# A change to a kernel

A Trainium2 kernel in raw Bass. Each change is traced through the code before it is run; then its result is given, and at the end why.

## The inputs

From the reference program:

~~~python
kernel_name = 'mk_flamingo_gated_d1_seqx_r4_070a16'
~~~

The reference program's inputs, by name, type and shape:

~~~text
x: float32 [16, 112, 256]
ctx_1024: float32 [16, 375, 256]
mask_BxS2_if0: int32 [16, 375]
g_xattn: float32 [1]
g_ffn: float32 [1]
L0_xattn_Wq: float32 [256, 256]
L0_xattn_Wk: float32 [256, 256]
L0_xattn_Wv: float32 [256, 256]
L0_xattn_Wo: float32 [256, 256]
L0_xattn_bo: float32 [256]
L0_ffn_ln_w: float32 [256]
L0_ffn_ln_b: float32 [256]
L0_ffn_router_w: float32 [256, 8]
L0_ffn_gate_w: float32 [8, 256, 512]
L0_ffn_up_w: float32 [8, 256, 512]
L0_ffn_down_w: float32 [8, 512, 256]
L0_ffn_sh_gate: float32 [256, 512]
L0_ffn_sh_up: float32 [256, 512]
L0_ffn_sh_down: float32 [512, 256]
~~~

## The kernel

This version passes the check below. Parts that the changes do not touch are left out, as marked.

~~~python
from contextlib import ExitStack
import concourse.bass as bass
from concourse import mybir
F32 = mybir.dt.float32
F32R = mybir.dt.float32r
BF16 = mybir.dt.bfloat16
I32 = mybir.dt.int32
U32 = mybir.dt.uint32
ALU = mybir.AluOpType
ACT = mybir.ActivationFunctionType
AX = mybir.AxisListType
B, S, D = 16, 112, 256
NK = 375
H, HD = 16, 16
E, FF = 8, 512
EPS = 1e-5
P = 128
T = B * S
KC = D // P
FC = FF // P
KEY_CHUNKS = [(0, 128), (128, 128), (256, NK - 256)]
HH = H // 2
PARTS = 3
ROUNDED_PAIRS = [(0, 0), (0, 1), (1, 0)]
K_PARTS = [0, 1, 2, 0, 1, 0]
Q_PARTS = [0, 0, 0, 1, 1, 2]
NPAIR = len(K_PARTS)
ROWS = NPAIR * HD
SHIFT_ROWS = 2
STACK = ROWS + SHIFT_ROWS
VW = HD + 1
HQ = HH * S
NB = 4 * S // 32
G, GB = 4, 4
GT = GB * S
TILES = (T + E * (P - 1)) // P
SLOTS = 3
assert TILES % SLOTS == 0
XROW = D + 1
NOBODY = 1 << 20
def build(nc, x, ctx, g_xattn, g_ffn, Wq, Wk, Wv, Wo, bo, ln_w, ln_b, router_w, gate_w, up_w, down_w,
          sh_gate, sh_up, sh_down, out):
    stack = ExitStack()
    with stack:
        def sem(name):
            return stack.enter_context(nc.semaphore(name))
        def sb(name, shape, dt=F32, scope=stack):
            return scope.enter_context(nc.sbuf_tensor(name, shape, dt))
        def bank(name, n=1):
            return stack.enter_context(nc.psum_tensor(name, [P, n * 512], F32))
        def need(eng, s, count):
            if not (isinstance(count, int) and count <= 0):
                eng.wait_ge(s, count)
        k_dram = nc.dram_tensor("k_parts_dram", [B, 2, PARTS, HD, HH, NK], BF16).ap()
        q_dram = nc.dram_tensor("q_parts_dram", [2, NPAIR, HD, HH, T], BF16).ap()
        xs_dram = nc.dram_tensor("sorted_rows_dram", [TILES * P, XROW], F32).ap()
        resid_dram = nc.dram_tensor("resid_dram", [T, D], F32).ap()
# ... lines 58 to 76 left out
        negmax = sb("negmax", [S, H])
        mparts = sb("mparts", [S, H, SHIFT_ROWS], BF16)
        lower = sb("lower", [S, S])
        ones = sb("ones", [S, P])
        iota_e = sb("iota_e", [S, E])
        iota_t = sb("iota_t", [P, TILES])
        start_t = sb("start_t", [P, TILES])
        raw = ExitStack()
        wraw = sb("wraw", [P, 4, KC, D], scope=raw)
        woX = sb("woX", [P, KC, 4, 4, 2, HD], scope=raw)
        qr = [sb(f"qr{p}", [P, GT], scope=raw) for p in range(2)]
        raw.close()
        raw2 = ExitStack()
        sg_raw = sb("sg_raw", [P, KC, FF], scope=raw2)
        su_raw = sb("su_raw", [P, KC, FF], scope=raw2)
        rw_raw = sb("rw_raw", [P, KC, E], scope=raw2)
        raw2.close()
        sg_lo = sb("sg_lo", [P, KC, FF], F32R)
        su_lo = sb("su_lo", [P, KC, FF], F32R)
        rw_lo = sb("rw_lo", [P, KC, E], F32R)
        xn2 = sb("xn2", [S, GB, D])
        xf0 = sb("xf0", [S, GB, D])
        s1 = ExitStack()
        cin = [sb(f"cin{p}", [P, 3, D], scope=s1) for p in range(2)]
        ctxT = [sb(f"ctxT{p}", [P, 2, KC, NK + 1], F32R, scope=s1) for p in range(2)]
        kp = sb("kp", [P, 2, PARTS, NK], BF16, scope=s1)
        kr = sb("kr", [P, 2, NK], scope=s1)
        vst = [sb(f"vst{p}", [P, 3, H, VW], scope=s1) for p in range(2)]
        wkT = sb("wkT", [P, 2, KC, D], F32R, scope=s1)
        wvT = sb("wvT", [P, 2, KC, D], F32R, scope=s1)
        zrow = sb("zrow", [P, XROW], scope=s1)
        kst = [sb(f"kst{p}", [STACK, H * NK + 16], BF16, scope=s1) for p in range(2)]
        qst = [sb(f"qst{p}", [STACK, H * S], BF16, scope=s1) for p in range(2)]
        s0 = ExitStack()
        wqT = sb("wqT", [P, KC, D], scope=s0)
        xn = sb("xn", [S, GB, D], scope=s0)
        xnT = [sb(f"xnT{p}", [P, KC, GT], scope=s0) for p in range(2)]
        qp = [[sb(f"qp{p}{o}", [P, PARTS, GT], BF16, scope=s0) for o in range(2)] for p in range(2)]
        s0.close()
        pT = [sb(f"pT{hh}", [P, 3, HQ], scope=s1) for hh in range(2)]
        turned = sb("turned", [P, NB, 32], scope=s1)
        rec = sb("rec", [P, NB], scope=s1)
        scaled = sb("scaled", [P, NB, 32], scope=s1)
        att = sb("att", [P, 4 * S], scope=s1)
        s1.close()
        s2 = ExitStack()
        eg = sb("eg", [P, E, KC, FF], scope=s2)
        xe = sb("xe", [S, B, XROW], scope=s2)
        s3 = ExitStack()
        xf = [xf0, sb("xf1", [S, GB, D], scope=s3)]
        passed = sb("passed", [P, TILES * E], scope=s3)
        before = sb("before", [S, B + 1, E], scope=s3)
        rank = sb("rank", [S, B, E], scope=s3)
        sg_hi = sb("sg_hi", [P, KC, FF], F32R, scope=s3)
        su_hi = sb("su_hi", [P, KC, FF], F32R, scope=s3)
        rw_hi = sb("rw_hi", [P, KC, E], F32R, scope=s3)
        sg, su, rw = (sg_hi, sg_lo), (su_hi, su_lo), (rw_hi, rw_lo)
        xfT = [sb(f"xfT{p}", [P, 2, KC, GT], F32R, scope=s3) for p in range(2)]
        silu = [sb(f"silu{p}", [P, GT], scope=s3) for p in range(2)]
        hT = sb("hT", [P, FC, GT], scope=s3)
        lgT = sb("lgT", [E, GT], scope=s3)
        s3.close()
        tg_round = [sb(f"tg_round{p}", [P, KC * FF], F32R, scope=s2) for p in range(SLOTS)]
        tg_rest = sb("tg_rest", [P, KC * FF], F32R, scope=s2)
        tu = sb("tu", [P, 2, KC * FF], F32R, scope=s2)
        td = sb("td", [P, 2, FC * D], F32R, scope=s2)
        gact = sb("gact", [P, FF], scope=s2)
        hrow = sb("hrow", [P, FF], scope=s2)
        xsT = sb("xsT", [P, 2, KC * P], F32R, scope=s2)
        hrT = sb("hrT", [P, 2, FC * P], F32R, scope=s2)
        lg = sb("lg", [S, GB, E], scope=s2)
        top = sb("top", [S, GB], scope=s2)
        score = sb("score", [S, GB], scope=s2)
        eq = sb("eq", [S, GB, E], scope=s2)
        pick = sb("pick", [S, GB], scope=s2)
        hot = sb("hot", [S, B, E], scope=s2)
        tot = sb("tot", [P, E], scope=s2)
        tot_i = sb("tot_i", [P, E], I32, scope=s2)
        ntile = sb("ntile", [P, E], scope=s2)
        upto = sb("upto", [P, E], scope=s2)
        first_row = sb("first_row", [P, E], scope=s2)
        texp = sb("texp", [P, TILES], scope=s2)
        texp_i = sb("texp_i", [P, TILES], I32, scope=s2)
        pos = sb("pos", [S, B], scope=s2)
        pos_i = sb("pos_i", [S, B], U32, scope=s2)
        xs = [sb(f"xs{p}", [P, XROW], scope=s2) for p in range(SLOTS)]
        who = [sb(f"who{p}", [P, 1], U32, scope=s2) for p in range(SLOTS)]
        resid = [sb(f"resid{p}", [P, D], scope=s2) for p in range(SLOTS)]
        s2.close()
        pair = bank("pair", 2)
        single = [bank(f"single{n}") for n in range(2, 8)]
        b0, b1 = pair[:, 0:512], pair[:, 512:1024]
        b2, b3, b4, b5, b6, b7 = (s[:, :] for s in single)
        ident_z, ident_ok, identb_ok = sem("ident_z"), sem("ident_ok"), sem("identb_ok")
        fill_ok = sem("fill_ok")
        wk_in, wv_in = sem("wk_in"), sem("wv_in")
        w2_in = sem("w2_in")
        x_in, small_in, sh_in = sem("x_in"), sem("small_in"), sem("sh_in")
        exp_in = sem("exp_in")
        zero_out = sem("zero_out")
        ones_v, pad_ok, turn_base = sem("ones_v"), sem("pad_ok"), sem("turn_base")
        wox_ok = sem("wox_ok")
        wT_done, wT_ok, wlo_ok = sem("wT_done"), sem("wT_ok"), sem("wlo_ok")
        woT_done, woT_ok = sem("woT_done"), sem("woT_ok")
        st_ok = sem("st_ok")
        lnv = sem("lnv")
        rs_ok = sem("rs_ok")
        xn_ok, xt_done = sem("xn_ok"), sem("xt_done")
        xt_a, xt_v = sem("xt_a"), sem("xt_v")
        qmm, q1_ok, qr_ok, q2_ok, q3_ok = sem("qmm"), sem("q1_ok"), sem("qr_ok"), sem("q2_ok"), sem("q3_ok")
        q_out = [[sem(f"q_out{p}{o}") for o in range(2)] for p in range(2)]
        tanh_ok, tb_ok, xb_ok = sem("tanh_ok"), sem("tb_ok"), sem("xb_ok")
        cin_in = [sem(f"cin_in{p}") for p in range(2)]
        ct_done = sem("ct_done")
        ct_hi, ct_lo = sem("ct_hi"), sem("ct_lo")
        kmm, vmm = sem("kmm"), sem("vmm")
        k1_ok, kr_ok, k2_ok, k3_ok = sem("k1_ok"), sem("kr_ok"), sem("k2_ok"), sem("k3_ok")
        v_a, v_v = sem("v_a"), sem("v_v")
        k_out = [sem(f"k_out{o}") for o in range(2)]
        k_in = [[sem(f"k_in{p}{hh}") for hh in range(2)] for p in range(2)]
        ones_k = sem("ones_k")
        smax, red = sem("smax"), sem("red")
        mp1, mp_ok = sem("mp1"), sem("mp_ok")
        mt_done, mt_ok = sem("mt_done"), sem("mt_ok")
        sc_done, exp_ok, pv_done = sem("sc_done"), sem("exp_ok"), sem("pv_done")
        turned_ok, rec_ok, scaled_ok, att_ok = sem("turned_ok"), sem("rec_ok"), sem("scaled_ok"), sem("att_ok")
        wo_done, x2_ok = sem("wo_done"), sem("x2_ok")
        const_ok, s2_init, s2_fill = sem("const_ok"), sem("s2_init"), sem("s2_fill")
        xn2_ok, xf_ok, xfb_ok = sem("xn2_ok"), sem("xf_ok"), sem("xfb_ok")
        xn2_scaled, base_ok = sem("xn2_scaled"), sem("base_ok")
        sw_hi, sw_lo = sem("sw_hi"), sem("sw_lo")
        xft_done, xft_hi, xft_lo = sem("xft_done"), sem("xft_hi"), sem("xft_lo")
        lgT_done, lgT_ok, lg_done = sem("lgT_done"), sem("lgT_ok"), sem("lg_done")
        rt = sem("rt")
        tanh_top, score_ok, xe_ok = sem("tanh_top"), sem("score_ok"), sem("xe_ok")
        g_done, u_done, silu_ok, h_ok = sem("g_done"), sem("u_done"), sem("silu_ok"), sem("h_ok")
        dn_done, y_ok, resid_out = sem("dn_done"), sem("y_ok"), sem("resid_out")
        rank_done, rk = sem("rank_done"), sem("rk")
        scat = sem("scat")
        xs_in = [sem(f"xs_in{p}") for p in range(SLOTS)]
        who_ok = sem("who_ok")
        resid_in = [sem(f"resid_in{p}") for p in range(SLOTS)]
        xst_done, xst_hi, xst_lo = sem("xst_done"), sem("xst_hi"), sem("xst_lo")
        tg_hi, tg_lo, tu_hi, tu_lo = sem("tg_hi"), sem("tg_lo"), sem("tu_hi"), sem("tu_lo")
        td_hi, td_lo = sem("td_hi"), sem("td_lo")
        gt_done, ut_done, gact_ok, hrow_ok = sem("gt_done"), sem("ut_done"), sem("gact_ok"), sem("hrow_ok")
        ht_done, hrt_hi, hrt_lo = sem("ht_done"), sem("hrt_hi"), sem("hrt_lo")
        dt_done, orow_ok = sem("dt_done"), sem("orow_ok")
        out_done = [sem(f"out_done{p}") for p in range(SLOTS)]
        ROUTER_STEPS = 6 + GB
        RANK_STEPS = 19
        def stats(ve, first, cols=slice(0, B)):
            me, mo = st[:, cols, 1], st[:, cols, 4]
            ve_, vo = st[:, cols, 2], st[:, cols, 5]
            nc.vector.tensor_tensor(mean[:, cols], me, mo, ALU.add).then_inc(lnv, 1)
            nc.vector.tensor_tensor(tmp[:, cols], me, mo, ALU.subtract).then_inc(lnv, 1)
            nc.vector.tensor_tensor(var[:, cols], ve_, vo, ALU.add).then_inc(lnv, 1)
            ve.wait_ge(lnv, first + 3)
            nc.vector.tensor_scalar(mean[:, cols], mean[:, cols], 0.5, None, ALU.mult).then_inc(lnv, 1)
            nc.vector.tensor_tensor(tmp[:, cols], tmp[:, cols], tmp[:, cols], ALU.mult).then_inc(lnv, 1)
            nc.vector.tensor_scalar(var[:, cols], var[:, cols], 1.0 / D, None, ALU.mult).then_inc(lnv, 1)
            ve.wait_ge(lnv, first + 6)
            nc.vector.scalar_tensor_tensor(out=var[:, cols], in0=tmp[:, cols], scalar=0.25, in1=var[:, cols],
                                           op0=ALU.mult, op1=ALU.add).then_inc(lnv, 1)
        STATS_STEPS = 7
        block = stack.enter_context(nc.Block())
        def g_lead(g):
            return 0 if g + 2 == G else 1
        def exists(b):
            return not isinstance(b, int) or b < B
        @block.sync
        def _(sp):
            def load_ctx(b, p):
                src = ctx[bass.ds(b, 1)]
                sp.dma_start(cin[p][:, 0:2, :], src[:, 0:256, :].rearrange("a (c p) d -> p (a c) d", p=P))\
                    .then_inc(cin_in[p], 16)
                sp.dma_start(cin[p][0:NK - 256, 2, :], src[:, 256:NK, :].rearrange("a p d -> (a p) d"))\
                    .then_inc(cin_in[p], 16)
            def load_ctx_after(b, p):
                sp.wait_ge(ct_done, 2 * b - 2)
                load_ctx(b, p)
            def weight(dst, w):
                return sp.dma_start(dst, w.rearrange("(k p) d -> p k d", p=P))
# ... lines 260 to 270 left out
            def store_keys(b, o):
                sp.wait_ge(k3_ok, 2 * b + o + 1)
                sp.dma_start(k_dram[bass.ds(b, 1), o].rearrange("a t d e k -> (d e) (a t) k"), kp[:, o, :, :])\
                    .then_inc(k_out[o], 16)
# ... lines 275 to 286 left out
            def store_queries(g):
                for o in range(2):
                    sp.wait_ge(q3_ok, 2 * g + o + 1)
                    row = 0
                    for part, n in enumerate((3, 2, 1)):
                        sp.dma_start(q_dram[o, row:row + n, :, :, g * GT:(g + 1) * GT].rearrange("t d e q -> (d e) t q"),
                                     qp[g % 2][o][:, part:part + 1, :].broadcast_to([P, n, GT])).then_inc(q_out[g % 2][o], 16)
                        row += n
# ... lines 295 to 311 left out
            def batch(b, p):
                if exists(b + 2):
                    store_keys(b + 2, 0)
                    store_keys(b + 2, 1)
                    load_stack(b + 2, p, 0)
                    load_stack(b + 2, p, 1)
                if exists(b + 4):
                    load_ctx_after(b + 4, p)
            def expert(e):
                for dst, w in ((eu, up_w), (ed, down_w)):
                    sp.dma_start(dst[:, bass.ds(e, 1), :, :],
                                 w[bass.ds(e, 1)].rearrange("e (k p) f -> p e k f", p=P)).then_inc(exp_in, 16)
# ... lines 324 to 344 left out
            def load_rows(t, p):
                need(sp, xst_done, t - 2)
                need(sp, who_ok, t - 2)
                sp.dma_start(xs[p][:, :], xs_dram[bass.ds(t * P, P), :]).then_inc(xs_in[p], 16)
# ... lines 349 to 355 left out
        def _(pe):
            def tr(out_, in_, n):
                return nc.tensor.transpose(out_, in_, ident[0:n, 0:n])
            pe.wait_ge(ident_ok, 1)
            def turn_weight(n, out_bank):
                for k in range(KC):
                    for o in range(KC):
                        mm = tr(out_bank[:, k * D + o * P:k * D + (o + 1) * P], wraw[:, n, o, k * P:(k + 1) * P], P)
                mm.then_inc(wT_done, 1)
            pe.wait_ge(wk_in, 16)
            turn_weight(0, b0)
            def turn_ctx(b, p, i, k):
                if k == 0:
                    pe.wait_ge(cin_in[p], 32 * i + 32)
                need(pe, (v_a, v_v)[k], b - 1)
                for c, (k0, n) in enumerate(KEY_CHUNKS):
                    mm = tr((b4, b5)[k][:, k0:k0 + n], cin[p][0:n, c, k * P:(k + 1) * P], n)
                mm.then_inc(ct_done, 1)
# ... lines 374 to 414 left out
            def turn_x(g):
                pe.wait_ge(xn_ok, GB * (g + 1))
                for k in range(KC):
                    need(pe, (xt_a, xt_v)[k], g)
                    for i in range(GB):
                        mm = tr((b6, b7)[k][:, i * S:(i + 1) * S], xn[:, i, k * P:(k + 1) * P], S)
                    mm.then_inc(xt_done, 1)
            def project_q(g, o):
                pe.wait_ge(xt_a, g + 1)
                pe.wait_ge(xt_v, g + 1)
                need(pe, qr_ok, 2 * g - 3 + o)
                for k in range(KC):
                    mm = nc.tensor.matmul((b0, b1, b2, b3)[2 * (g % 2) + o][:, 0:GT], wqT[:, k, o * P:(o + 1) * P],
                                          xnT[g % 2][:, k, :], start=(k == 0), stop=(k == KC - 1))
                mm.then_inc(qmm, 1)
# ... lines 430 to 438 left out
            def max_scores(b, p, heads):
                for h in heads:
                    if h % HH == 0:
                        pe.wait_ge(k_in[p][h // HH], 32 * (b - p) + 64)
                    need(pe, red, 16 * b + h - 1)
                    nc.tensor.matmul((b2, b3)[h % 2][0:S, 0:NK], qst[p][0:ROWS, h * S:(h + 1) * S],
                                     kst[p][0:ROWS, h * NK:(h + 1) * NK], start=True, stop=True).then_inc(smax, 1)
# ... lines 446 to 466 left out
            def values(b, p, hh):
                pe.wait_ge(exp_ok, 6 * b + 3 * hh + 3)
                if isinstance(b, int) and b == 0:
                    pe.wait_ge(turn_base, 1)
                if hh == 0:
# ... lines 472 to 482 left out
            def output(b, turns):
                pe.wait_ge(att_ok, b + 1)
                pe.wait_ge(mt_ok, turns)
                for g in range(4):
                    mm = nc.tensor.matmul(b7[0:S, 0:D], att[:, g * S:(g + 1) * S], woT[:, g, :],
                                          start=(g == 0), stop=(g == 3))
                mm.then_inc(wo_done, 1)
            def batch(b, p, i, first=False):
                nxt = exists(b + 1)
                keys = 2 * b + 5 if exists(b + 2) else 2 * B - 1
                def maxima(*heads):
                    if nxt:
                        max_scores(b + 1, 1 - p, heads)
                scores(b, p, 0, 0)
                maxima(0, 1)
                turn_max(b, p, 1)
                if not first:
                    values(b - 1, 1 - p, 1)
                maxima(2, 3)
# ... lines 502 to 517 left out
                maxima(10, 11)
                if not first:
                    output(b - 1, 2 * b + 3 if nxt else 2 * B)
                maxima(12, 13)
# ... lines 522 to 538 left out
            turn_max(0, 0, 0)
            batch(0, 0, 0, first=True)
            batch(1, 1, 0)
            with pe.Fori(1, B // 2 - 2) as i:
# ... lines 543 to 563 left out
            def turn_logits(g):
                pe.wait_ge(lgT_ok, g + 1)
                for i in range(GB):
                    mm = tr(b2[0:S, GT + i * E:GT + (i + 1) * E], lgT[:, i * S:(i + 1) * S], E)
                mm.then_inc(lg_done, 1)
# ... lines 569 to 577 left out
            def down(g, j):
                need(pe, y_ok, 2 * g - 1 + j)
                if g == 0 and j == 0:
                    pe.wait_ge(x2_ok, B)
                for i in range(2):
                    for f in range(FC):
                        if j == 0 and i == 0:
                            pe.wait_ge(h_ok, FC * g + f + 1)
                        at = (2 * j + i) * S
                        mm = nc.tensor.matmul((b7, b0)[j][0:S, i * D:(i + 1) * D], hT[:, f, at:at + S], sd[:, f, :],
                                              start=(f == 0), stop=(f == FC - 1))
                mm.then_inc(dn_done, 1)
            def ranks():
                pe.wait_ge(rt, ROUTER_STEPS * G)
# ... lines 592 to 622 left out
            TERMS = [(0, 0), (1, 0), (0, 1)]
            def turn_rows(t, p, i):
                pe.wait_ge(xs_in[p], 16 * i + 16)
                need(pe, xst_lo, t)
                for k in range(KC):
                    mm = tr(b0[:, k * P:(k + 1) * P], xs[p][:, k * P:(k + 1) * P], P)
                mm.then_inc(xst_done, 1)
# ... lines 630 to 653 left out
            def turn_hidden(t):
                pe.wait_ge(hrow_ok, t + 1)
                need(pe, hrt_lo, t)
                for f in range(FC):
                    mm = tr(b1[:, f * P:(f + 1) * P], hrow[:, f * P:(f + 1) * P], P)
                mm.then_inc(ht_done, 1)
# ... lines 660 to 672 left out
            def tile(t, p, i):
                gate(t, p)
                turn_hidden(t - 1)
                up(t)
                if not (isinstance(t, int) and t + 1 == TILES):
                    turn_rows(t + 1, (p + 1) % SLOTS, i + (p + 1) // SLOTS)
                tile_down(t - 1)
# ... lines 680 to 694 left out
        def _(act):
            def copy(o, i_, scale=1.0):
                return nc.scalar.activation(o, i_, ACT.Copy, scale=scale)
            def by_dim(w, src):
                return (w.rearrange("p k (o d e) -> p (k o) d e", o=2, d=HD),
                        src[:, 0:KC * D].rearrange("p (ko e d) -> p ko d e", e=HH, d=HD))
            def put_weight(n, w, src):
                act.wait_ge(wT_done, n + 1)
                for ko in range(4):
                    o_, i_ = by_dim(w, src)
                    mm = copy(o_[:, ko], i_[:, ko], scale=HD ** -0.5 if n == 2 else 1.0)
                mm.then_inc(wT_ok, 1)
            put_weight(0, wkT[:, 0], b0)
            def round_ctx(b, p, k):
                act.wait_ge(ct_done, 2 * b + k + 1)
                need(act, vmm, 2 * b - 2)
                copy(ctxT[p][:, 0, k, 0:NK], (b4, b5)[k][:, 0:NK]).then_inc(ct_hi, 1)
            def first_part(b, o):
                act.wait_ge(kmm, 2 * b + o + 1)
                need(act, k_out[o], 16 * b)
                copy(kp[:, o, 0, :], (b4, b5)[o][:, 0:NK]).then_inc(k1_ok, 1)
            def second_part(b, o):
                act.wait_ge(kr_ok, 2 * b + o + 1)
                copy(kp[:, o, 1, :], kr[:, o, :]).then_inc(k2_ok, 1)
            def put_values(b, p):
                act.wait_ge(vmm, 2 * b + 1)
                need(act, pv_done, 2 * b - 2)
                copy(vst[p][:, 0:2, :, 0:HD], b4.rearrange("p (c h d) -> p c h d", c=2, h=H)).then_inc(v_a, 1)
# ... lines 723 to 739 left out
            def put_x(g):
                act.wait_ge(xt_done, 2 * g + 1)
                need(act, qmm, 2 * g - 2)
                copy(xnT[g % 2][:, 0, :], b6[:, 0:GT]).then_inc(xt_a, 1)
            def q_first(g, o):
                act.wait_ge(qmm, 2 * g + o + 1)
                need(act, q_out[g % 2][o], 16 * PARTS * (g // 2))
                copy(qp[g % 2][o][:, 0, :], (b0, b1, b2, b3)[2 * (g % 2) + o][:, 0:GT]).then_inc(q1_ok, 1)
            def q_second(g, o):
                act.wait_ge(qr_ok, 2 * g + o + 1)
                copy(qp[g % 2][o][:, 1, :], qr[o][:, :]).then_inc(q2_ok, 1)
# ... lines 751 to 767 left out
            def put_max(b, p, hh):
                act.wait_ge(mt_done, 2 * b + hh + 1)
                need(act, sc_done, 6 * b - 12 + 3 * hh + 3)
                copy(qst[p][ROWS:STACK, hh * HQ:(hh + 1) * HQ], b7.bitcast(BF16)[ROWS:STACK, 0:HQ])\
                    .then_inc(mt_ok, 1)
# ... lines 773 to 790 left out
                exps(b, 1, 1)
                if exists(b + 3):
                    round_ctx(b + 3, 1 - p, 0)
                exps(b, 1, 2)
                if exists(b + 3):
                    round_ctx(b + 3, 1 - p, 1)
            put_values(0, 0)
            for k in range(KC):
                round_ctx(2, 0, k)
            put_max(0, 0, 0)
            act.wait_ge(q3_ok, 2 * G)
            for p in range(2):
                for o in range(2):
                    act.wait_ge(q_out[p][o], 16 * PARTS * G // 2)
            batch(0, 0)
            batch(1, 1)
            with act.Fori(1, B // 2 - 2) as i:
                batch(2 * i, 0)
                batch(2 * i + 1, 1)
            for b in range(B - 4, B):
                batch(b, b % 2)
            def round_xf(g):
                for k in range(KC):
                    act.wait_ge(xft_done, 2 * g + k + 1)
                    copy(xfT[g % 2][:, 0, k, :], (b0, b1)[k][:, 0:GT]).then_inc(xft_hi, 1)
            act.wait_ge(sh_in, 64)
            for hi, raw_ in ((sg_hi, sg_raw), (su_hi, su_raw), (rw_hi, rw_raw)):
                copy(hi[:, :, :], raw_[:, :, :]).then_inc(sw_hi, 1)
            def silu_chunk(g, f):
                n = FC * g + f
                act.wait_ge(g_done, n + 1)
                need(act, h_ok, n - 1)
                nc.scalar.activation(silu[f % 2][:, :], (b3, b5)[f % 2][:, 0:GT], ACT.Silu).then_inc(silu_ok, 1)
            def top_score(g):
                act.wait_ge(rt, ROUTER_STEPS * g + 2)
                need(act, xe_ok, GB * g)
                nc.scalar.activation(score[:, :], top[:, :], ACT.Tanh, scale=0.5).then_inc(tanh_top, 1)
            def group(g, last=False):
                for f in range(FC):
                    silu_chunk(g, f)
                    if f == g_lead(g) and not last:
                        round_xf(g + 1)
                if not last:
                    top_score(g + 1)
            round_xf(0)
            top_score(0)
            for g in range(G):
                group(g, last=(g == G - 1))
            def expert_of(t):
                return nc.scalar.value_load(texp_i[0:1, bass.ds(t, 1)], min_val=0, max_val=E - 1)
            def round_expert(e, whole, part, done):
                copy(part, whole[:, bass.ds(e, 1), :, :].rearrange("p a k f -> p (a k f)")).then_inc(done, 1)
            def round_gate(t, p, e):
                need(act, gt_done, t - 2)
                round_expert(e, eg, tg_round[p][:, :], tg_hi)
            def round_up(t, e):
                need(act, ut_done, t)
                round_expert(e, eu, tu[:, 0, :], tu_hi)
            def round_down(t, e):
                need(act, dt_done, t)
                round_expert(e, ed, td[:, 0, :], td_hi)
            def round_rows(t):
                act.wait_ge(xst_done, t + 1)
                copy(xsT[:, 0, :], b0[:, 0:D]).then_inc(xst_hi, 1)
            def gate_silu(t):
                act.wait_ge(gt_done, t + 1)
                need(act, hrow_ok, t)
                nc.scalar.activation(gact[:, :], b3, ACT.Silu).then_inc(gact_ok, 1)
            def round_hidden(t):
                act.wait_ge(ht_done, t + 1)
                copy(hrT[:, 0, :], b1).then_inc(hrt_hi, 1)
            act.wait_ge(rk, RANK_STEPS)
            act.wait_ge(exp_in, 16 * 3 * E)
            act.wait_ge(h_ok, FC * G)
            def tile(t, p):
                last = isinstance(t, int) and t + 1 == TILES
                further = isinstance(t, int) and t + 2 >= TILES
                this = expert_of(t)
                if not last:
                    following = expert_of(t + 1)
                if not further:
                    second = expert_of(t + 2)
                if not (isinstance(t, int) and t == 0):
                    round_hidden(t - 1)
                gate_silu(t)
                if not last:
                    round_rows(t + 1)
                    round_up(t + 1, following)
                round_down(t, this)
                if not further:
                    round_gate(t + 2, (p + 2) % SLOTS, second)
            e = expert_of(0)
            round_gate(0, 0, e)
            round_rows(0)
            round_up(0, e)
            round_gate(1, 1, expert_of(1))
            for p in range(SLOTS):
                tile(p, p)
            with act.Fori(1, TILES // SLOTS - 1) as i:
                for p in range(SLOTS):
                    tile(SLOTS * i + p, p)
            for p in range(SLOTS):
                tile(TILES - SLOTS + p, p)
            round_hidden(TILES - 1)
        @block.vector
        def _(ve):
            ve.wait_ge(ident_ok, 1)
            nc.vector.tensor_copy(identb[:, :], ident[:, :]).then_inc(identb_ok, 1)
            for p in range(2):
                nc.vector.memset(vst[p][:, :, :, :], 1.0).then_inc(ones_v, 1)
                nc.vector.memset(ctxT[p][:, :, :, NK:NK + 1].bitcast(F32), 0.0).then_inc(pad_ok, 1)
            def put_wo():
                ve.wait_ge(woT_done, 1)
                for n in range(2):
                    nc.vector.tensor_copy(woT[:, 2 * n:2 * n + 2, :].rearrange("p g d -> p (g d)"), (b3, b7)[n])\
                        .then_inc(woT_ok, 1)
            def spread_wo():
                ve.wait_ge(w2_in, 32)
                ve.wait_ge(fill_ok, 1)
                for o in range(KC):
                    last = nc.vector.tensor_copy(woX[:, o, :, :, 0, :],
                                                 wraw[:, 3, o, :].rearrange("p (g j d) -> p g j d", g=4, j=4))
                last.then_inc(wox_ok, 1)
            def rest_ctx(b, p):
                for k in range(KC):
                    ve.wait_ge(ct_hi, 2 * b + k + 1)
                    if k == 0:
                        need(ve, vmm, 2 * b - 2)
                    nc.vector.tensor_tensor(ctxT[p][:, 1, k, 0:NK], (b4, b5)[k][:, 0:NK], ctxT[p][:, 0, k, 0:NK],
                                            ALU.subtract).then_inc(ct_lo, 1)
            def by_dim(w, src):
                return (w.rearrange("p k (o d e) -> p (k o) d e", o=2, d=HD),
                        src[:, 0:KC * D].rearrange("p (ko e d) -> p ko d e", e=HH, d=HD))
            def rest_wk():
                ve.wait_ge(wT_ok, 1)
                hi, src = by_dim(wkT[:, 0], b0)
                lo, _ = by_dim(wkT[:, 1], b0)
                for ko in range(4):
                    last = nc.vector.tensor_tensor(lo[:, ko], src[:, ko], hi[:, ko], ALU.subtract)
                last.then_inc(wlo_ok, 1)
            def rest_wv():
                ve.wait_ge(wT_ok, 2)
                nc.vector.tensor_tensor(wvT[:, 1].rearrange("p k d -> p (k d)"), b1,
                                        wvT[:, 0].rearrange("p k d -> p (k d)"), ALU.subtract).then_inc(wlo_ok, 1)
            def rest(b, o):
                ve.wait_ge(k1_ok, 2 * b + o + 1)
                need(ve, k3_ok, 2 * b - 1 + o)
                nc.vector.tensor_tensor(kr[:, o, :], (b4, b5)[o][:, 0:NK], kp[:, o, 0, :], ALU.subtract).then_inc(kr_ok, 1)
            def put_values(b, p):
                ve.wait_ge(vmm, 2 * b + 2)
                need(ve, pv_done, 2 * b - 2)
                n = KEY_CHUNKS[2][1]
                nc.vector.tensor_copy(vst[p][0:n, 2, :, 0:HD], b5[0:n, 0:D].rearrange("p (h d) -> p h d", h=H)).then_inc(v_v, 1)
            def statistics(b):
                nc.vector.bn_stats(st[:, bass.ds(b, 1), :].rearrange("p a n -> p (a n)"),
                                   xall[:, bass.ds(b, 1), :].rearrange("p a n -> p (a n)")).then_inc(st_ok, 1)
            rest_wk()
            rest_ctx(0, 0)
            rest_wv()
            ve.wait_ge(x_in, 16)
            for b in range(4):
                statistics(b)
            for o in range(2):
                rest(0, o)
            for b in range(4, 8):
                statistics(b)
            rest_ctx(1, 1)
            for b in range(8, B):
                statistics(b)
            ve.wait_ge(st_ok, B)
            stats(ve, 0)
            spread_wo()
            def norm_x(g):
                need(ve, xt_done, 2 * g)
                for i in range(GB):
                    b = GB * g + i
                    nc.vector.tensor_scalar(xn[:, i, :], xall[:, b, :], mean[:, b:b + 1], rstd[:, b:b + 1],
                                            ALU.subtract, ALU.mult).then_inc(xn_ok, 1)
            def put_x(g):
                ve.wait_ge(xt_done, 2 * g + 2)
                need(ve, qmm, 2 * g - 2)
                nc.vector.tensor_copy(xnT[g % 2][:, 1, :], b7[:, 0:GT]).then_inc(xt_v, 1)
            def q_rest(g, o):
                ve.wait_ge(q1_ok, 2 * g + o + 1)
                need(ve, q3_ok, 2 * g - 1 + o)
                nc.vector.tensor_tensor(qr[o][:, :], (b0, b1, b2, b3)[2 * (g % 2) + o][:, 0:GT], qp[g % 2][o][:, 0, :],
                                        ALU.subtract).then_inc(qr_ok, 1)
# ... lines 978 to 991 left out
            def maxima(b, heads):
                for h in heads:
                    ve.wait_ge(smax, 16 * b + h + 1)
                    if h % HH == 0:
                        need(ve, mp_ok, 2 * b - 1 + h // HH)
                    nc.vector.tensor_reduce(negmax[:, h:h + 1], (b2, b3)[h % 2][0:S, 0:NK], AX.X, ALU.max,
                                            negate=True).then_inc(red, 1)
# ... lines 999 to 1006 left out
            def turn_out(b):
                ve.wait_ge(pv_done, 2 * b + 2)
                need(ve, scaled_ok, b)
                nc.vector.transpose(turned[:, :, :].rearrange("p a n -> p (a n)"), b6[:, 0:4 * S]).then_inc(turned_ok, 1)
                ve.wait_ge(turned_ok, b + 1)
                nc.vector.reciprocal(rec[:, :], turned[:, :, HD]).then_inc(rec_ok, 1)
            def turn_back(b):
                ve.wait_ge(scaled_ok, b + 1)
                need(ve, wo_done, b)
                nc.vector.transpose(att[:, :], scaled[:, :, :].rearrange("p a n -> p (a n)")).then_inc(att_ok, 1)
            def add_attention(b):
                ve.wait_ge(wo_done, b + 1)
                xb = xall[:, bass.ds(b, 1), :].rearrange("p a n -> p (a n)")
                nc.vector.scalar_tensor_tensor(out=xb, in0=b7[0:S, 0:D], scalar=tanhs[0:S, 0:1], in1=xb,
                                               op0=ALU.mult, op1=ALU.add).then_inc(x2_ok, 1)
            def statistics_of_output(b):
                ve.wait_ge(x2_ok, b + 1)
                statistics(b)
            def batch(b, p, first=False):
                nxt = exists(b + 1)
                if nxt:
                    maxima(b + 1, (0, 1))
                if not first:
                    turn_out(b - 1)
                if nxt:
# ... lines 1032 to 1034 left out
                if nxt:
                    maxima(b + 1, (4, 5))
                if not first:
                    turn_back(b - 1)
                if exists(b + 2):
                    rest(b + 2, 1)
                if nxt:
# ... lines 1042 to 1045 left out
                    maxima(b + 1, (10, 11))
                if not first:
                    add_attention(b - 1)
                if nxt:
                    maxima(b + 1, (12, 13, 14, 15))
                    split_max(b + 1, 1)
                if exists(b + 3):
                    rest_ctx(b + 3, 1 - p)
                if not first:
                    statistics_of_output(b - 1)
            nc.vector.memset(b6, 0.0).then_inc(turn_base, 1)
# ... lines 1057 to 1065 left out
            ve.wait_ge(xb_ok, 1)
            batch(0, 0, first=True)
            batch(1, 1)
            with ve.Fori(1, B // 2 - 2) as i:
                batch(2 * i, 0)
                batch(2 * i + 1, 1)
            def normalise(g):
                need(ve, base_ok, g)
                for i in range(GB):
                    b = GB * g + i
                    nc.vector.tensor_scalar(xn2[:, i, :], xall[:, b, :], mean[:, b:b + 1], rstd[:, b:b + 1],
                                            ALU.subtract, ALU.mult).then_inc(xn2_ok, 1)
            def normalise_again(g):
                need(ve, xft_done, 2 * g - 2)
                for i in range(GB):
                    ve.wait_ge(xn2_ok, GB * g + i + 1)
                    nc.vector.scalar_tensor_tensor(out=xf[g % 2][:, i, :], in0=xn2[:, i, :],
                                                   scalar=rstd2[:, GB * g + i:GB * g + i + 1],
                                                   in1=lnw[:, :], op0=ALU.mult, op1=ALU.mult).then_inc(xf_ok, 1)
# ... lines 1085 to 1098 left out
            def rest_xf(g):
                for k in range(KC):
                    ve.wait_ge(xft_hi, 2 * g + k + 1)
                    nc.vector.tensor_tensor(xfT[g % 2][:, 1, k, :], (b0, b1)[k][:, 0:GT], xfT[g % 2][:, 0, k, :],
                                            ALU.subtract).then_inc(xft_lo, 1)
            def put_logits(g):
                ve.wait_ge(lgT_done, g + 1)
                nc.vector.tensor_copy(lgT[:, :], b2[0:E, 0:GT]).then_inc(lgT_ok, 1)
# ... lines 1107 to 1139 left out
            def hidden(g, f):
                n = FC * g + f
                ve.wait_ge(silu_ok, n + 1)
                ve.wait_ge(u_done, n + 1)
                if f == 0:
                    need(ve, dn_done, 2 * g)
                nc.vector.tensor_tensor(hT[:, f, :], silu[f % 2][:, :], (b4, b6)[f % 2][:, 0:GT], ALU.mult).then_inc(h_ok, 1)
            def add_shared(g, j):
                ve.wait_ge(dn_done, 2 * g + j + 1)
                if j == 0:
                    ve.wait_ge(base_ok, g + 1)
                xb = xall[:, GB * g + 2 * j:GB * g + 2 * j + 2, :]
                nc.vector.scalar_tensor_tensor(out=xb, in0=(b7, b0)[j][0:S, :].rearrange("p (a n) -> p a n", a=2),
                                               scalar=tanhs[0:S, 1:2], in1=xb, op0=ALU.mult, op1=ALU.add).then_inc(y_ok, 1)
# ... lines 1154 to 1191 left out
            nc.vector.memset(before[:, 0, :], 0.0).then_inc(s2_init, 1)
            ve.wait_ge(const_ok, 4)
            ve.wait_ge(s2_init, 1)
            router(0)
            rows_to_route(0)
            for g in range(G):
                for f in range(FC):
                    if g + 2 == G and f == FC - 1:
                        router(g + 1)
                    hidden(g, f)
                    if g + 1 < G and f == g_lead(g):
                        rest_xf(g + 1)
                    if g + 1 < G and f == g_lead(g) + 1:
                        put_logits(g + 1)
                        if g == G - 3:
                            ve.wait_ge(rs_ok, 14)
                            normalise(g + 2)
                if g + 2 < G:
                    router(g + 1)
                    rows_to_route(g + 1)
                if g == 0:
                    ve.wait_ge(st_ok, 2 * B)
                    stats(ve, 2 * STATS_STEPS, slice(B - GB, B))
                if g + 2 == G:
                    tiles_and_places()
                    rows_to_route(g + 1)
                add_shared(g, 0)
                if g + 3 < G:
                    normalise(g + 2)
                if g + 2 < G:
                    normalise_again(g + 2)
                add_shared(g, 1)
            def expert_of(t):
                return nc.vector.value_load(texp_i[0:1, bass.ds(t, 1)], min_val=0, max_val=E - 1)
            def rest_expert(e, whole, rounded, rest, done):
                nc.vector.tensor_tensor(rest, whole[:, bass.ds(e, 1), :, :].rearrange("p a k f -> p (a k f)"),
                                        rounded, ALU.subtract).then_inc(done, 1)
            def rest_gate(t, p, e):
                ve.wait_ge(tg_hi, t + 1)
                need(ve, gt_done, t)
                rest_expert(e, eg, tg_round[p][:, :], tg_rest[:, :], tg_lo)
            def rest_up(t, e):
                ve.wait_ge(tu_hi, t + 1)
                rest_expert(e, eu, tu[:, 0, :], tu[:, 1, :], tu_lo)
            def rest_rows(t):
                ve.wait_ge(xst_hi, t + 1)
                nc.vector.tensor_tensor(xsT[:, 1, :], b0[:, 0:D], xsT[:, 0, :], ALU.subtract).then_inc(xst_lo, 1)
            def hidden_rows(t):
                ve.wait_ge(gact_ok, t + 1)
                ve.wait_ge(ut_done, t + 1)
                need(ve, ht_done, t)
                nc.vector.tensor_tensor(hrow[:, :], gact[:, :], b4, ALU.mult).then_inc(hrow_ok, 1)
            def take_who(t, p, i):
                ve.wait_ge(xs_in[p], 16 * i + 16)
                need(ve, out_done[p], 16 * i)
                nc.vector.tensor_copy(who[p][:, :], xs[p][:, D:XROW].bitcast(U32)).then_inc(who_ok, 1)
            def rest_hidden(t):
                ve.wait_ge(hrt_hi, t + 1)
                nc.vector.tensor_tensor(hrT[:, 1, :], b1, hrT[:, 0, :], ALU.subtract).then_inc(hrt_lo, 1)
            def finish_rows(t, p, i):
                ve.wait_ge(dt_done, t + 1)
                ve.wait_ge(resid_in[p], 16 * i + 16)
                nc.vector.scalar_tensor_tensor(out=resid[p][:, :], in0=b7[:, 0:D], scalar=tanhs[:, 1:2], in1=resid[p][:, :],
                                               op0=ALU.mult, op1=ALU.add).then_inc(orow_ok, 1)
            def tile(t, p, i):
                following = None
                if not (isinstance(t, int) and t + 1 == TILES):
                    following = expert_of(t + 1)
                rest_hidden(t - 1)
                take_who(t, (p + 1) % SLOTS, i + (p + 1) // SLOTS)
                if following is not None:
                    rest_gate(t + 1, (p + 2) % SLOTS, following)
                    rest_rows(t + 1)
                hidden_rows(t)
                if following is not None:
                    rest_up(t + 1, following)
                finish_rows(t - 1, p, i)
            take_who(0, 0, 0)
            e = expert_of(0)
            rest_gate(0, 0, e)
            rest_rows(0)
            rest_up(0, e)
            e = expert_of(1)
            rest_gate(1, 1, e)
            hidden_rows(0)
            rest_rows(1)
            rest_up(1, e)
            for p in range(SLOTS):
                tile(1 + p, p, 0)
            with ve.Fori(1, TILES // SLOTS - 1) as i:
                for p in range(SLOTS):
                    tile(SLOTS * i + p + 1, p, i)
            for p in range(SLOTS - 1):
                tile(TILES - SLOTS + p + 1, p, TILES // SLOTS - 1)
            rest_hidden(TILES - 1)
            finish_rows(TILES - 1, SLOTS - 1, TILES // SLOTS - 1)
        @block.gpsimd
        def _(pool):
            nc.gpsimd.memset(ident[:, :], 0.0).then_inc(ident_z, 1)
            pool.wait_ge(ident_z, 1)
            nc.gpsimd.affine_select(out=ident[:, :], in_=ident[:, :], compare_op=ALU.not_equal, fill=1.0, base=0,
                                    pattern=[[-1, P]], channel_multiplier=1).then_inc(ident_ok, 1)
            nc.gpsimd.memset(woX[:, :, :, :, :, :], 0.0).then_inc(fill_ok, 1)
            nc.gpsimd.memset(zrow[:, 0:D], 0.0).then_inc(fill_ok, 1)
            nc.gpsimd.memset(zrow[:, D:XROW].bitcast(I32), NOBODY).then_inc(fill_ok, 1)
            nc.gpsimd.memset(mhalf[:, :], -0.5).then_inc(fill_ok, 1)
            nc.gpsimd.memset(ones[:, :], 1.0).then_inc(fill_ok, 1)
            pool.wait_ge(fill_ok, 5)
            nc.gpsimd.affine_select(out=lower[:, :], in_=ones[:, 0:S], compare_op=ALU.is_gt, fill=0.0, base=0,
                                    pattern=[[1, S]], channel_multiplier=-1).then_inc(const_ok, 1)
            for dst, first, step, n in ((iota_e, E, 1, E), (iota_t, 0, 1, TILES), (start_t, 0, P, TILES)):
                nc.gpsimd.iota(dst[:, :], pattern=[[step, n]], base=first, channel_multiplier=0,
                               allow_small_or_imprecise_dtypes=True).then_inc(const_ok, 1)
            pool.wait_ge(const_ok, 4)
            for p in range(2):
                need(pool, ones_k, 2 * p)
                nc.gpsimd.memset(kst[p][ROWS:STACK, :], 1.0).then_inc(ones_k, 1)
                nc.gpsimd.memset(kst[p][0:ROWS, H * NK:H * NK + 16], 0.0).then_inc(ones_k, 1)
            pool.wait_ge(ones_k, 4)
            def third_part(b, o):
                pool.wait_ge(k2_ok, 2 * b + o + 1)
                nc.gpsimd.tensor_tensor(kp[:, o, 2, :], kr[:, o, :], kp[:, o, 1, :], ALU.subtract).then_inc(k3_ok, 1)
            for o in range(2):
                third_part(0, o)
            pool.wait_ge(lnv, STATS_STEPS)
            pool.wait_ge(fill_ok, 4)
            nc.gpsimd.tensor_scalar(tmp[:, :], var[:, :], EPS, 1.0, ALU.add, ALU.mult).then_inc(rs_ok, 1)
            pool.wait_ge(rs_ok, 1)
            nc.gpsimd.tensor_tensor(rstd[:, :], tmp[:, :], mhalf[:, :], ALU.pow).then_inc(rs_ok, 1)
            for o in range(2):
                third_part(1, o)
            for g in range(G):
                for o in range(2):
                    pool.wait_ge(q2_ok, 2 * g + o + 1)
                    nc.gpsimd.tensor_tensor(qp[g % 2][o][:, 2, :], qr[o][:, :], qp[g % 2][o][:, 1, :], ALU.subtract)\
                        .then_inc(q3_ok, 1)
            pool.wait_ge(ones_k, 4)
            pool.wait_ge(tanh_ok, 1)
            nc.gpsimd.tensor_scalar(bo_b[:, :], bo_b[:, :], tanhs[0:S, 0:1], 0.0, ALU.mult, ALU.add).then_inc(tb_ok, 1)
            pool.wait_ge(tb_ok, 1)
            pool.wait_ge(xn_ok, B)
            nc.gpsimd.tensor_tensor(xall[:, :, :], xall[:, :, :], bo_b[:, None, :].broadcast_to([S, B, D]),
                                    ALU.add).then_inc(xb_ok, 1)
            def rsqrt(first, cols):
                def step(n, out_, a, b_, op):
                    pool.wait_ge(rs_ok, n)
                    nc.gpsimd.tensor_tensor(out_[:, cols], a[:, cols], b_[:, cols], op).then_inc(rs_ok, 1)
                def plus_eps(src):
                    nc.gpsimd.tensor_scalar(tmp[:, cols], src[:, cols], EPS, 1.0, ALU.add, ALU.mult).then_inc(rs_ok, 1)
                pool.wait_ge(lnv, STATS_STEPS * (2 + (first - 2) // 6))
                plus_eps(var)
                step(first + 1, rstd, tmp, mhalf, ALU.pow)
                step(first + 2, tmp, var, rstd, ALU.mult)
                step(first + 3, tmp, tmp, rstd, ALU.mult)
                pool.wait_ge(rs_ok, first + 4)
                plus_eps(tmp)
                step(first + 5, rstd2, tmp, mhalf, ALU.pow)
            def shift(g):
                pool.wait_ge(xf_ok, GB * g + GB)
                nc.gpsimd.tensor_tensor(xf[g % 2][:, :, :], xf[g % 2][:, :, :], lnb[:, None, :].broadcast_to([S, GB, D]), ALU.add)\
                    .then_inc(xfb_ok, 1)
            def base(g):
                nc.gpsimd.tensor_scalar(xn2[:, :, :], xn2[:, :, :], tanhs[0:S, 1:2], 0.0, ALU.mult, ALU.add)\
                    .then_inc(xn2_scaled, 1)
                pool.wait_ge(xn2_scaled, g + 1)
                xg = xall[:, GB * g:GB * g + GB, :]
                nc.gpsimd.tensor_tensor(xg, xg, xn2[:, :, :], ALU.add).then_inc(base_ok, 1)
            def scale_out(b):
                pool.wait_ge(rec_ok, b + 1)
                need(pool, att_ok, b)
                nc.gpsimd.tensor_tensor(scaled[:, :, :], turned[:, :, :], rec[:, :, None].broadcast_to([P, NB, 32]),
                                        ALU.mult).then_inc(scaled_ok, 1)
            def batch(b):
                scale_out(b - 1)
                if exists(b + 2):
                    third_part(b + 2, 0)
                    third_part(b + 2, 1)
            for o in range(2):
                third_part(2, o)
            batch(1)
            with pool.Fori(2, B - 2) as b:
                batch(b)
            batch(B - 2)
            rsqrt(2, slice(0, B - GB))
            shift(0)
            batch(B - 1)
            base(0)
            scale_out(B - 1)
            shift(1)
            base(1)
            rsqrt(8, slice(B - GB, B))
            nc.gpsimd.iota(xe[:, :, D].bitcast(I32), pattern=[[S, B]], base=0, channel_multiplier=1).then_inc(s2_fill, 1)
            for p in range(SLOTS):
                nc.gpsimd.memset(resid[p][:, :], 0.0).then_inc(s2_fill, 1)
            for g in range(2, G):
                shift(g)
                base(g)
            pool.wait_ge(rk, RANK_STEPS)
            pool.wait_ge(s2_fill, 1 + SLOTS)
            for b in range(B):
                pool.wait_ge(xe_ok, b + 1)
                nc.gpsimd.indirect_dma_start(out=xs_dram[:, :], out_offset=bass.IndirectOffsetOnAxis(ap=pos_i[:, b:b + 1], axis=0),
                                             in_=xe[:, b, :], in_offset=None).then_inc(scat, 16)
            def fetch(t):
                p = t % SLOTS
                pool.wait_ge(who_ok, t + 1)
                nc.gpsimd.indirect_dma_start(out=resid[p][:, :], out_offset=None, in_=resid_dram[:, :],
                                             in_offset=bass.IndirectOffsetOnAxis(ap=who[p][:, 0:1], axis=0),
                                             bounds_check=T - 1, oob_is_err=False).then_inc(resid_in[p], 16)
            def expert_of(t):
                return nc.gpsimd.value_load(texp_i[0:1, t:t + 1], min_val=0, max_val=E - 1)
            def rest_down(t, e):
                pool.wait_ge(td_hi, t + 1)
                nc.gpsimd.tensor_tensor(td[:, 1, :], ed[:, bass.ds(e, 1), :, :].rearrange("p a k f -> p (a k f)"),
                                        td[:, 0, :], ALU.subtract).then_inc(td_lo, 1)
            def store(t):
                p = t % SLOTS
                pool.wait_ge(orow_ok, t + 1)
                nc.gpsimd.indirect_dma_start(out=out.rearrange("b s d -> (b s) d"),
                                             out_offset=bass.IndirectOffsetOnAxis(ap=who[p][:, 0:1], axis=0),
                                             in_=resid[p][:, :], in_offset=None,
                                             bounds_check=T - 1, oob_is_err=False).then_inc(out_done[p], 16)
            pool.wait_ge(resid_out, 16 * G)
            fetch(0)
            e = expert_of(0)
            for t in range(TILES):
                rest_down(t, e)
                if t + 1 < TILES:
                    e = expert_of(t + 1)
                    fetch(t + 1)
                if t > 0:
                    store(t - 1)
            store(TILES - 1)
            for p in range(SLOTS):
                pool.wait_ge(out_done[p], 16 * TILES // SLOTS)
_OUTS = [((B, S, D), "float32")]
def kernel(**inputs):
    import numpy as _np
    import concourse.bacc as _bacc
    from concourse.bass_utils import run_bass_kernel_spmd as _run
    nc = _bacc.Bacc("TRN2", target_bir_lowering=False, num_devices=1)
    names = ["x", "ctx_1024", "g_xattn", "g_ffn", "L0_xattn_Wq", "L0_xattn_Wk", "L0_xattn_Wv", "L0_xattn_Wo",
             "L0_xattn_bo", "L0_ffn_ln_w", "L0_ffn_ln_b", "L0_ffn_router_w", "L0_ffn_gate_w", "L0_ffn_up_w",
             "L0_ffn_down_w", "L0_ffn_sh_gate", "L0_ffn_sh_up", "L0_ffn_sh_down"]
    arrays, args = {}, []
    for name in names:
        a = _np.ascontiguousarray(inputs[name])
        arrays[f"in_{name}"] = a
        args.append(nc.dram_tensor(f"in_{name}", a.shape, mybir.dt.from_np(a.dtype), kind="ExternalInput").ap())
    shape, dtype = _OUTS[0]
    args.append(nc.dram_tensor("out_0", shape, mybir.dt.from_np(_np.dtype(dtype)), kind="ExternalOutput").ap())
    build(nc, *args)
    r = _run(nc, [arrays], core_ids=[0])
    return r.results[0]["out_0"]
~~~

## The check

Each version is built for the chip and then run in the instruction-level simulator with its race detector on. The run must end, and the outputs must be finite and agree with the reference within bounds. A version can fail by a data race, a semaphore race, a deadlock, NaN or inf, wrong values, a read of memory that it has not written, or a refusal by the build. The simulator fills memory that was never written with NaN and refuses most reads of bytes that still belong to an earlier tile.

## Change 1, to the kernel above

~~~diff
--- before.py
+++ after.py
@@ -865,25 +865,29 @@
             def tile(t, p):
                 last = isinstance(t, int) and t + 1 == TILES
                 further = isinstance(t, int) and t + 2 >= TILES
-                this = expert_of(t)
+                first = isinstance(t, int) and t == 0
+                if not first:
+                    this = expert_of(t)
                 if not last:
                     following = expert_of(t + 1)
                 if not further:
                     second = expert_of(t + 2)
-                if not (isinstance(t, int) and t == 0):
+                if not first:
                     round_hidden(t - 1)
                 gate_silu(t)
                 if not last:
                     round_rows(t + 1)
                     round_up(t + 1, following)
-                round_down(t, this)
+                if not first:
+                    round_down(t, this)
                 if not further:
                     round_gate(t + 2, (p + 2) % SLOTS, second)
             e = expert_of(0)
             round_gate(0, 0, e)
+            round_up(0, e)
+            round_down(0, e)
+            round_gate(1, 1, expert_of(1))
             round_rows(0)
-            round_up(0, e)
-            round_gate(1, 1, expert_of(1))
             for p in range(SLOTS):
                 tile(p, p)
             with act.Fori(1, TILES // SLOTS - 1) as i:
@@ -1266,11 +1270,11 @@
                 if following is not None:
                     rest_up(t + 1, following)
                 finish_rows(t - 1, p, i)
-            take_who(0, 0, 0)
             e = expert_of(0)
             rest_gate(0, 0, e)
+            rest_up(0, e)
+            take_who(0, 0, 0)
             rest_rows(0)
-            rest_up(0, e)
             e = expert_of(1)
             rest_gate(1, 1, e)
             hidden_rows(0)
@@ -1411,11 +1415,12 @@
                                              out_offset=bass.IndirectOffsetOnAxis(ap=who[p][:, 0:1], axis=0),
                                              in_=resid[p][:, :], in_offset=None,
                                              bounds_check=T - 1, oob_is_err=False).then_inc(out_done[p], 16)
+            rest_down(0, expert_of(0))
             pool.wait_ge(resid_out, 16 * G)
             fetch(0)
-            e = expert_of(0)
             for t in range(TILES):
-                rest_down(t, e)
+                if t > 0:
+                    rest_down(t, e)
                 if t + 1 < TILES:
                     e = expert_of(t + 1)
                     fetch(t + 1)
~~~

### Trace

1. Hunks in order.
 - ACT `tile`: with `first` true, `expert_of(0)`, `round_hidden` and `round_down(0, ...)` are skipped.
 - ACT prologue: the order becomes gate 0, up 0, down 0, gate 1, then `round_rows(0)`. It touches `tg_round[0]`, `tg_round[1]`, `tu[:, 0]`, `td[:, 0]`, `xsT[:, 0]`, bank b0, and `tg_hi`, `tu_hi`, `td_hi`, `xst_hi`.
 - Vector prologue: `rest_up(0, e)` moves ahead of `take_who(0, 0, 0)` and `rest_rows(0)`. It touches `tu[:, 1]` and `tu_lo`.
 - Pool: `rest_down(0, expert_of(0))` moves ahead of `pool.wait_ge(resid_out, 16 * G)`. It touches `td[:, 1]` and `td_lo`.
 - Pool loop: trip 0 skips `rest_down`.

2. ACT counts. The prologue gives `tg_hi` 1, `tu_hi` 1, `td_hi` 1, `tg_hi` 2, `xst_hi` 1. Tile 0 then does `gate_silu(0)`, rows 1 (`xst_hi` 2), up 1 under `need(act, ut_done, 1)` (`tu_hi` 2) and gate 2 (`tg_hi` 3). Tile 1 does `round_down(1)` under `dt_done` 1 and reaches `td_hi` 2. Inside the Fori, t = 3..17 is a register value, so `first` is False and `this` is bound. Tile 20 raises `td_hi` to 21. TILES = 2808 // 128 = 21, so each tile rounds its down weight exactly once.

3. Does any engine now wait in a circle? ACT's early copies wait only for `rk`, `exp_in` and `h_ok` 16. Vector's `rest_gate(0)` needs `tg_hi` 1 and its `rest_up(0)` needs `tu_hi` 1, both raised before ACT waits for `xst_done` 1. Pool's `rest_down(0)` needs `td_hi` 1, also raised before that wait, and `who_ok` 1 comes from Vector without any help from Pool. Vector's `tu_lo` 1, `xst_lo` 1 and `tg_lo` 2 still arrive. The printed waits form no cycle.

4. Pool counts. `rest_down(0)` waits for `td_hi` 1 and gives `td_lo` 1. Trip 0 fetches row set 1. Trip 1 runs `rest_down(1)` at `td_hi` 2 with the `e` set by trip 0's `expert_of(1)`. Trip 20 waits for 21. `e` is always bound before use. `ed` is resident because ACT passed `exp_in` before raising `td_hi`.

5. The moved writes land in SBUF that has had earlier tenants. `s3.close()` precedes `tg_round`, so the later s2 tensors reuse the s3 bytes. Offsets per partition from the s3 base:
 - `xf1` 0-4096, `passed` 672 bytes to 4768, `before` 544 to 5312, `rank` 512 to 5824.
 - `sg_hi` to 9920, `su_hi` to 14016, `rw_hi` to 14080.
 - `xfT0` (2·2·448·4 = 7168) to 21248, `xfT1` to 28416.
 - `silu0` to 30208, `silu1` to 32000.
 - `hT` (4·448·4 = 7168) 32000-39168, `lgT` to 40960.

 The new tenants:
 - `tg_round` 0-12288, `tg_rest` to 16384.
 - `tu` 16384-24576.
 - `td` 24576-32768, with `td[:, 0]` 24576-28672 and `td[:, 1]` 28672-32768.

6. ACT's early `tu[:, 0]` (16384-20480) lies on `xfT0`. Group 2's gate and up matmuls read that buffer. `hidden` waits `u_done` and `silu_ok` before `h_ok`, and `act.wait_ge(h_ok, FC * G)` stands before the copy. That line orders the gate and up reads.

7. ACT's early `td[:, 0]` lies on `xfT1` and the first 256 bytes of `silu0`. Group 3's gate and up matmuls finish before `h_ok` 16, and Vector's read of `silu0` in `hidden(3, 2)` gives `h_ok` 15. This write is ordered as well. The router's reads of `xfT1` for group 3 are partly in left-out code (`router_logits`), but Vector's printed `router(3)` precedes `hidden(2, 3)`.

8. `tg_round[1]` (4096-8192) lies on `passed`, `before`, `rank` and part of `sg_hi`. Routing use is behind `rk` 19, and gate use of `sg_hi` is behind `h_ok` 16. The interior of `ranks` is left out, but Vector calls `tiles_and_places()` at g = 2, before `hidden(3, 3)`. No fault shows here.

9. Vector's early `tu[:, 1]` (20480-24576) follows `add_shared(3, 1)` in Vector's order, and that waits `dn_done` 8. The write therefore comes after the last down matmul.

10. Is Pool's `td[:, 1]` clear of its old tenants? It spans 28672-32768 and `hT` starts at 32000, so 768 bytes overlap: `hT[:, 0, 0:192]`. PE reads them in `down(3, 0)` through `hT[:, f, at:at + S]` with f = 0: `at` = 0 covers columns 0-111 and `at` = 112 covers columns 112-223. The i = 0, f = 3 matmul waits `h_ok` 16, and the i = 1, f = 0 matmul is issued after it. So a read of columns 112-191 comes after the very count that releases ACT.

11. What orders Pool's write after that read? Pool's chain is `pool.wait_ge(td_hi, t + 1)`, then ACT's `round_down(0)`, then `rk`, `exp_in` and `h_ok` 16. `need(act, dt_done, 0)` waits for nothing. `h_ok` 16 comes from Vector's `hidden(3, 3)`, ahead of `add_shared(3, 0)`, the place where Vector learns `dn_done` 7. Pool's own earlier waits (`rk`, `xe_ok` up to 16) come from routing done at g = 2 and earlier, and `s2_fill` comes from Pool's own iota and memsets. None of these carries the completion of `down(3, 0)`.

12. Before the change at least two things covered it. ACT raised `td_hi` 1 only after `gate_silu(0)` had waited `gt_done` 1, whose tile gate matmul follows the shared part on PE; the Trainium skill's tensor-engine page says matmuls complete in program order. Pool also stood behind `resid_out`, the residual store. Both edges are gone from the path to `rest_down(0)`.

13. Could the layout spare it? Rounding `passed` and `before` up to 64 bytes moves `hT` to 32064, still below 32768. Could `exp_in` carry the edge? The Sync lines that place the expert loads and their waits (324-344) are left out; no printed line ties them to `dn_done` or `y_ok`.

14. Weighing. Counts, operands and progress hold, and the ACT and Vector moves are covered by `h_ok` and by Vector's own order. The remaining fault is Pool's subtraction into `td[:, 1]` against PE's read of `hT` in `down(3, 0)`, a write after read with no semaphore path between Pool and PE. The forecast is that the race detector reports it, whatever the timing; wrong values would be only a later effect.

Verdict before the run: it fails with a data race (chance of passing: 12 in 100).

### Result

The version failed with a data race.

~~~text
RaceCondition: Single-core race (core 0)
WRITE(td) without proper synchronization with prior op READ(hT) which is PE instruction #3072, but this WRITE is only synchronized with PE instructions through #3071.
Prior Instruction I-2864 :  PE Matmult wait:S[h_ok]>=13 out=[dt.float32@single7_set:[[512, 112], [1, 256]]] in=[dt.float32@sd_set:[[1024, 128], [1, 256]], dt.float32@hT_set:[[1792, 128], [1, 112]]] start_tensor_calc=True stop_tensor_calc=False tile_size=(128, 128) tile_position=(0, 0) 
Current Instruction I-6123 :  PL TensorTensor out=[dt.float32r@td_set+1024:[[2048, 128], [1, 1024]]] in=[dt.float32@ed_set:R[Pool_tmp_6128][[8192, 128], [1, 1024]], dt.float32r@td_set:[[2048, 128], [1, 1024]]] op=AluOpType.subtract  update:S[td_lo]++1
~~~

## Trying a fix

Steps 10 and 11 found it: the td write, starting at element 1024, is Pool's early rest_down(0), and PE #3072 is down(3, 0)'s first hT read, beyond the ordered #3071. Pool itself must wait for dn_done; its write alone touches hT, so ACT's and Vector's moves can stay.

~~~diff
--- before.py
+++ after.py
@@ -1416,4 +1416,5 @@
                                              in_=resid[p][:, :], in_offset=None,
                                              bounds_check=T - 1, oob_is_err=False).then_inc(out_done[p], 16)
+            pool.wait_ge(dn_done, 2 * G)
             rest_down(0, expert_of(0))
             pool.wait_ge(resid_out, 16 * G)
~~~

The eight down calls raise dn_done to exactly 2 * G, and the last follows every read of hT on PE, so Pool's write is ordered behind them. Those calls need only h_ok, y_ok and x2_ok, none of which comes from rest_down, so no circle forms. Pool still subtracts before resid_out. The remaining risk is a second race hidden by the first, perhaps with a tenant in left-out code. Chance of passing: 88 in 100.

The patched version passed the check.

The run confirms that `pool.wait_ge(dn_done, 2 * G)` supplies the missing order in the simulator; the patched version was not run on a chip. It cures the fault and keeps the whole reordering, giving up only the overlap of Pool's first subtraction with the last shared down matmuls. A wait for 7 would also cover the shared bytes, since `down(3, 1)` reads other columns. A wait on ACT before `round_down(0, e)` is another place.

## Why change 1 failed

The deciding rule comes from the Trainium skill's overview: engines are independent, and unsynchronised access to one memory is a real hazard. Before the change, ACT's `gt_done` wait inside `gate_silu(0)` and Pool's stand behind `resid_out` protected the write. The residual store and its wait stand in left-out lines, so the printed code does not show how `resid_out` followed the down matmuls. The failing version was not run on a chip; nothing in it makes the old reads finish before Pool's write.

The trace in hindsight. The forecast was right. Steps 10 and 11 decided it, with the right buffer, engines and missing edge. Step 10 stressed the i = 1, f = 0 read. The read that the message names is the i = 0, f = 0 one, which lies wholly inside the overlapping columns (192, or 176 with padding); columns 112-223 lie there only in part.

Step 3 is false in "without any help from Pool": the rows behind `xs_in` come from Pool's `indirect_dma_start(out=xs_dram[:, :]`. Those scatters precede `rest_down(0, ...)` in Pool's code, so its conclusion about a cycle stands.

Steps 7 and 8 leaned on left-out router and rank lines, and step 13 on left-out Sync lines. The result settles step 13's doubt about `exp_in`: no edge came that way. The patched version supports the ACT and Vector moves in the simulator.

To carry over. When the first write of a buffer that reuses closed-scope bytes is moved earlier, compute the byte overlap and check that the writer's wait chain carries the completion of every earlier read and write of those bytes, not merely the count that lets a reader start.
